# A change to a kernel

A Trainium2 kernel in raw Bass. Each change is traced through the code before it is run; then its result is given, and at the end why.

## The inputs

From the reference program:

~~~python
kernel_name = 'mk_audio_tower_d2_tok_audfeat1024_r4_430b46'
~~~

The reference program's inputs, by name, type and shape:

~~~text
x: float32 [4, 128, 750]
L0_tok_W: float32 [256, 128]
L0_tok_b: float32 [256]
L0_attn_Wq: float32 [256, 256]
L0_attn_Wk: float32 [256, 256]
L0_attn_Wv: float32 [256, 256]
L0_ffn_wq: float32 [256, 256]
L0_ffn_wk: float32 [256, 256]
L0_ffn_wv: float32 [256, 256]
L0_ffn_wo: float32 [256, 256]
L0_ffn_w1: float32 [256, 1024]
L0_ffn_w2: float32 [1024, 256]
L0_ffn_w3: float32 [256, 1024]
L0_ffn_attn_norm_w: float32 [256]
L0_ffn_ff_norm_w: float32 [256]
L0_ffn_moe_norm_w: float32 [256]
L0_ffn_router_w: float32 [256, 8]
L0_ffn_ew1: float32 [8, 256, 256]
L0_ffn_ew2: float32 [8, 256, 256]
L0_ffn_ew3: float32 [8, 256, 256]
L1_attn_Wqkv: float32 [256, 768]
L1_attn_Wout: float32 [256, 256]
L1_ffn_w1: float32 [1024, 256]
L1_ffn_b1: float32 [1024]
L1_ffn_w2: float32 [256, 1024]
L1_ffn_b2: float32 [256]
~~~

## The kernel

This version passes the check below. Parts that the changes do not touch are left out, as marked.

~~~python
from contextlib import ExitStack
import concourse.bass as bass
from concourse import mybir
import numpy as np
F32 = mybir.dt.float32
F32R = mybir.dt.float32r
BF16 = mybir.dt.bfloat16
U32 = mybir.dt.uint32
ACT = mybir.ActivationFunctionType
ALU = mybir.AluOpType
AX_X = mybir.AxisListType.X
P = 128
B, C_IN, T = 4, 128, 750
D, KC = 256, 2
# ... lines 15 to 28 left out
    def at(self, i, k=None):
# ... lines 30 to 46 left out
class Memory:
# ... lines 48 to 50 left out
    def sb(self, name, shape, dt):
        return self.stack.enter_context(self.nc.sbuf_tensor(name, shape, dt))
    def ps(self, name, shape):
        return self.stack.enter_context(self.nc.psum_tensor(name, shape, F32))
    def sem(self, name):
        return self.keep.enter_context(self.nc.semaphore(name))
# ... lines 57 to 60 left out
class Trips:
    def __init__(self, steps, length, units):
        def order(*batches):
# ... lines 64 to 66 left out
            for _, (name, w, args) in sorted(found, key=lambda x: x[0]):
# ... lines 68 to 70 left out
        assert all(-length <= at < 2 * length for at, _ in steps)
        self.before, n_before = order(1)
# ... lines 73 to 75 left out
        self.after, n_after = order(-1)
# ... lines 77 to 79 left out
    def number(self, t, place):
        return (0, self.starts[t] + place) if isinstance(t, int) else (t, self.at_1 + place)
# ... lines 82 to 100 left out
def stage_tok_attn(nc, keep, io, h, ident, identb):
    with ExitStack() as stack:
# ... lines 103 to 126 left out
        prod = m.sb("a_prod", [P, 4, T], F32)
        rot = m.sb("a_rot", [P, 2, KC, T], F32)
        qk_hi = m.sb("a_qk_hi", [P, 2, KC, T], F32R)
        qk_lo = m.sb("a_qk_lo", [P, 2, KC, T], F32R)
        v_hi = m.sb("a_v_hi", [TT, NT, D], F32R)
        v_lo = m.sb("a_v_lo", [TT, NT, D], F32R)
        neg_max = m.sb("a_neg_max", [TT, NT], F32)
        denom = m.sb("a_denom", [TT, NT], F32)
        rden = m.sb("a_rden", [TT, NT], F32)
        probs = m.sb("a_probs", [TT, 2, T], F32)
        pT_hi = m.sb("a_pT_hi", [TT, 2, NT, TT], F32R)
        pT_lo = m.sb("a_pT_lo", [TT, 2, NT, TT], F32R)
        ps = m.ps("a_ps", [P, 8, BANK])
# ... lines 140 to 146 stand in the diff
        set_hi = m.sem("a_set_hi")
        set_lo = m.sem("a_set_lo")
        set_scale = m.sem("a_set_scale")
        set_const = m.sem("a_set_const")
        steps = [(EMA_AT - NT, ("ema", ())), (NORM_AT - NT, ("norm", ()))]
        steps += over(TOK_AT - NT, NORM_AT - NT - 0.01, [("tok", (g,)) for g in range(3)])
        steps += over(UT_AT - NT, QK_AT - NT, [("uT", (g,)) for g in range(len(UT))])
        steps += over(QK_AT - NT, QK_BY - NT, [("qk", (n, ec, s)) for n in range(2) for s in range(2) for ec in range(KC)])
        steps += [(QK_BY - NT, ("rotate", ()))] + over(CUT_AT - NT, CUT_BY - NT, [("cut", (s, n)) for s in range(2) for n in range(2)])
        steps += over(5 + WEIGH_AT - NT + 0.01, V_BY, [("v", (g,)) for g in range(3)])
        for i in range(NT):
            steps += [(i, ("scores", (i,))), (i + TURN_AT, ("turn", (i,))), (i + WEIGH_AT, ("weigh", (i,)))]
        trips = Trips(steps, NT, {"tok", "uT", "qk", "v", "weigh"})
# ... lines 160 to 164 left out
        def at(name, t, which, k=None):
# ... lines 166 to 177 left out
        block = stack.enter_context(nc.Block())
        loads = 16 * 11
        @block.sync
        def _(sp):
            sp.dma_start(wt_raw[:], io["L0_tok_W"].rearrange("(c p) d -> p c d", p=P)).then_inc(load, 16)
            sp.dma_start(x_sb[:], io["x"].rearrange("b c t -> c b t")).then_inc(load, 16)
            for n, name in enumerate(("L0_attn_Wq", "L0_attn_Wk")):
                sp.dma_start(w_raw[:, n], io[name].rearrange("(p c) d -> p c d", c=KC)).then_inc(load, 16)
            sp.dma_start(w_raw[:, 2], io["L0_attn_Wv"].rearrange("(c p) d -> p c d", p=P)).then_inc(load, 16)
            for k in range(2):
                sp.dma_start(bias[:, k], io["L0_tok_b"].rearrange("(a d) -> a d", a=1).to_broadcast([TT, D]))\
                  .then_inc(load, 16)
            sp.dma_start(cos[:], io["cos_one"]).then_inc(load, 16)
            sp.dma_start(sin[:], io["sin_one"]).then_inc(load, 16)
            sp.dma_start(mask[:], io["mask_next"]).then_inc(load, 16)
            sp.dma_start(half[:], io["minus_half"]).then_inc(load, 16)
        @block.tensor
        def _(pe):
            pe.wait_ge(load, loads)
# ... lines 197 to 211 left out
            def step(t, kind, which, args, p):
# ... lines 213 to 248 left out
                elif kind == "scores":
                    (i,) = args
                    pe.wait_ge(c["qk_lo"].sem, at("qk_lo", t, which, 2 if width(i) < HALF else 4))
                    if i >= 2 or not (isinstance(t, int) and t == 0):
# ... lines 253 to 284 left out
        @block.scalar
        def _(act):
# ... lines 287 to 290 left out
            def step(t, kind, which, args, p):
# ... lines 292 to 310 left out
                elif kind == "scores":
                    (i,) = args
                    act.wait_ge(c["neg_max"].sem, at("neg_max", t, which, i + 1))
                    if i >= 2 or not (isinstance(t, int) and t == 0):
# ... lines 315 to 317 left out
                elif kind == "turn":
                    (i,) = args
                    act.wait_ge(c["pT_mm"].sem, at("pT_mm", t, which, i + 1))
                    if i >= 2 or not (isinstance(t, int) and t == 0):
# ... lines 322 to 327 left out
        @block.gpsimd
        def _(pool):
            keep.shared.start(pool, c)
            pool.memset(decay[:], 0.9).then_inc(set_const, 1)
            pool.wait_ge(load, loads)
            pool.tensor_scalar(w_raw[:, 0], w_raw[:, 0], float(D) ** -0.5, None, ALU.mult).then_inc(set_scale, 1)
            def step(t, kind, which, args, p):
                if kind == "norm":
                    pool.wait_ge(c["ve"].sem, at("ve", t, which))
                    pool.tensor_tensor(rstd[:], rstd[:], half[:], ALU.pow).then_inc(c["rstd"].sem, 1)
                elif kind == "rotate":
                    for n in range(2):
                        pool.wait_ge(c["rope_mul"].sem, at("rope_mul", t, which, 8 * n + 8))
                        if n == 0:
                            pool.wait_ge(c["qk_lo"].sem, at("qk_lo", t, which, 0))
                        pool.tensor_tensor(rot[:, n, 0], prod[:, 0], prod[:, 1], ALU.subtract)\
                            .then_inc(c["rope_sum"].sem, 1)
                        pool.tensor_tensor(rot[:, n, 1], prod[:, 2], prod[:, 3], ALU.add)\
                            .then_inc(c["rope_sum"].sem, 1)
            trips.run(pool, step)
        @block.vector
        def _(dve):
            dve.wait_ge(set_wT, 1)
            dve.tensor_scalar(tok_wT[:], ps[:, 0, 0:D], 0.5, None, ALU.mult)
# ... lines 352 to 356 left out
            dve.wait_ge(set_const, 1)
            def step(t, kind, which, args, p):
# ... lines 359 to 361 left out
                if kind == "ema":
                    rows = x_sb[:, t + which, :]
                    dve.tensor_scalar(xs[:], rows, 0.1, None, ALU.mult).then_inc(c["xs"].sem, 1)
                    dve.wait_ge(c["xs"].sem, at("xs", t, which))
                    dve.tensor_tensor_scan(fwd[:], decay[:], xs[:], x_sb[:, t + which, 0:1], ALU.mult, ALU.add)\
                       .then_inc(c["scan"].sem, 1)
                    dve.tensor_tensor_scan(bwd[:, ::-1], decay[:], xs[:, ::-1], x_sb[:, t + which, T - 1:T], ALU.mult,
# ... lines 369 to 380 left out
                elif kind == "norm":
# ... lines 382 to 388 left out
                    for i in range(NT):
                        dve.tensor_scalar(u[:, i], h[:, tile_no(t, which, i), :], mv[:, i, 0:1], rstd[:, i:i + 1],
                                          ALU.subtract, ALU.mult).then_inc(c["u"].sem, 1)
# ... lines 392 to 401 left out
                elif kind == "qk":
# ... lines 403 to 406 left out
                    for k, table in (((0, cos), (2, sin)), ((1, sin), (3, cos)))[ec]:
                        dve.tensor_tensor(prod[:, k, s0:s1], ps[:, bank, 0:s1 - s0], table[:, s0:s1], ALU.mult)\
# ... lines 409 to 439 left out
                elif kind == "weigh":
# ... lines 441 to 443 left out
                    dve.scalar_tensor_tensor(h[:, tile, :], ps[:TT, bank, 0:D], rden[:, i:i + 1], h[:, tile, :],
                                             ALU.mult, ALU.add).then_inc(c["h_upd"].sem, 1)
# ... lines 446 to 450 left out
H, HD = 16, 16
HG = 4
GROUPS = H // HG
SLOTS = ((0, 0), (0, 1), (1, 0), (1, 1), (0, 2), (2, 0))
STACK = len(SLOTS) * HD
ROWS = STACK + 3
E_N = 8
WINDOW = 128
def stage_heads(nc, keep, io, h, ident, identb, local, route=None, scratch=None):
    L = "d" if local else "b"
    with ExitStack() as stack:
# ... lines 462 to 465 left out
        mask_w = 2 * TT + 2 if local else TT
# ... lines 467 to 471 left out
        one = m.sb(f"{L}_one", [P, 1], F32)
# ... lines 473 to 479 left out
        q_st = m.sb(f"{L}_q_st", [ROWS, H, T], BF16)
        k_st = m.sb(f"{L}_k_st", [ROWS, H, T], BF16)
        v_ext = m.sb(f"{L}_v_ext", [TT, NT, H, 2 * HD], F32)
# ... lines 483 to 487 left out
        pw = 2 * TT + 2 if local else T
# ... lines 489 to 495 left out
        if local:
# ... lines 497 to 526 left out
        for i in range(NT):
            if local:
# ... lines 529 to 541 left out
            whole = min(pw, T - j * TT)
            for c0 in range(0, whole, BANK // TT * TT):
                n = min(BANK // TT * TT, whole - c0)
                nh = max(1, min(HG, BANK // n))
                for h0 in range(0, HG, nh):
                    seconds.append((j, h0, nh, n, c0))
        N_SEC = len(seconds)
        load = m.sem(f"{L}_load")
        set_w = m.sem(f"{L}_set_w")
        set_hi = m.sem(f"{L}_set_hi")
        set_const = m.sem(f"{L}_set_const")
        SIDE = (2, 3, 6, 7)
        NS = len(SIDE)
# ... lines 555 to 562 stand in the diff
                for k, (jj, h0, nh, n, c0) in enumerate(seconds):
                    if jj == j:
                        steps.append((at_col, ("second", (g, k))))
                        at_col += nh * (n + TT)
                if j >= 1:
                    steps.append((at_col, ("weigh", (g, j - 1))))
                    at_col += HG * min(pw, T - (j - 1) * TT)
            steps.append((at_col, ("weigh", (g, NT - 1))))
            at_col += HG * TT
            return [(g + 0.999 * a / at_col, s) for a, s in steps] + [(g + 0.9995, ("weighed", (g,)))]
        rows_out = []
        for i in range(NT + 2):
            rows_out += [(name, (i - lag,)) for name, lag in (("back", 0), ("oT", 1), ("wo", 2)) if 0 <= i - lag < NT]
        steps_of_batch = []
        if not local:
            steps_of_batch += [(GROUPS + ROWS_OUT_BY, ("rms", ()))]
            steps_of_batch += over(GROUPS + ROWS_OUT_BY, GROUPS + NORMED_BY,
                                   [(name, (i,)) for name in ("hd", "hdT") for i in range(NT)])
            steps_of_batch += [(KEEP_AT - GROUPS + 0.001, ("keep", ()))]
        steps_of_batch += over(GROUPS, GROUPS + ROWS_OUT_BY, rows_out)
        steps_of_batch += [(FRONT_AT - GROUPS, ("norm", ()))]
        steps_of_batch += over(FRONT_AT + 0.14 - GROUPS, FRONT_AT + 0.30 - GROUPS, [("uT", (k,)) for k in range(len(UT))])
        for n in range(2):
            t0 = FRONT_AT + 0.36 - GROUPS + 0.35 * n
            steps_of_batch += over(t0, t0 + 0.30, [("qk", (n, ec, s)) for s in range(2) for ec in range(KC)])
            steps_of_batch += [(t0 + 0.33, ("cut", (n,)))]
        if not local:
            steps_of_batch += over(FRONT_AT + 1.1 - GROUPS, FRONT_AT + 1.2 - GROUPS, [("router", ()), ("route", ())])
        steps_of_batch += [(-4e-4 + 1e-4 * k, ("v", (k,))) for k in range(3)]
        for g in range(GROUPS):
            steps_of_batch += weigh_group(g)
            t0 = g - 1 - AHEAD
            steps_of_batch += over(t0, t0 + FIRSTS_BY, [("first", (g, k)) for k in range(len(firsts))])
            steps_of_batch += [(t0 + FIRSTS_BY, ("maxima", (g,)))]
            steps_of_batch += over(t0 + TURN_AT, t0 + TURN_AT + 0.04, [("turn", (g, k)) for k in range(2)])
            steps_of_batch += [(t0 + MAX_IN_AT, ("max_in", (g,)))]
        trips = Trips(steps_of_batch, GROUPS, {"uT", "qk", "router", "v", "first", "turn", "back", "oT", "wo", "hdT"})
        assert trips.per % NS == 0
        SPLITS = 1 if local else KC * 2
        LOADS = len(SLOTS) * (4 if local else 2)
# ... lines 603 to 611 left out
        def at(name, t, which, k=None):
# ... lines 613 to 623 left out
        with ExitStack() as inner:
            raw = pv_sb[:].rearrange("p g t -> p (g t)")[:, 0:3 * KC * D].rearrange("p (n k e) -> p n k e", n=3, k=KC)
            rawp = o_full[:].rearrange("p (n k) e -> p n k e", k=KC)
            names = ("L0_ffn_wq", "L0_ffn_wk", "L0_ffn_wv")
            block = inner.enter_context(nc.Block())
            n_loads = 16 * (9 if local else 10)
            @block.sync
            def _(sp):
                for n in range(3):
                    src = io["L1_attn_Wqkv"][:, n * D:(n + 1) * D] if local else io[names[n]]
                    sp.dma_start(raw[:, n], src.rearrange("(k p) e -> p k e", p=P)).then_inc(load, 16)
                src = io["L1_attn_Wout" if local else "L0_ffn_wo"]
                sp.dma_start(wo[:], src.rearrange("(k p) e -> p k e", p=P)).then_inc(load, 16)
                sp.dma_start(mask_q[:], io["mask_window_q" if local else "mask_causal_q"]).then_inc(load, 16)
                sp.dma_start(mask_k[:], io["mask_window_k" if local else "mask_causal_k"]).then_inc(load, 16)
                sp.dma_start(half[:], io["minus_half"]).then_inc(load, 16)
                if local:
                    sp.dma_start(cos[:], io["cos_heads"]).then_inc(load, 16)
                    sp.dma_start(sin[:], io["sin_heads"]).then_inc(load, 16)
                else:
                    sp.dma_start(r_raw[:], io["L0_ffn_router_w"].rearrange("(k p) e -> p k e", p=P)).then_inc(load, 16)
                    sp.dma_start(norm_w[:], io["L0_ffn_attn_norm_w"].rearrange("(a d) -> a d", a=1)
# ... lines 646 to 668 stand in the diff
                    act.wait_ge(set_w, n + 1)
                    act.activation(w_hi[:, n], rawp[:, n], ACT.Copy).then_inc(set_hi, 1)
                if not local:
                    act.wait_ge(load, n_loads)
# ... lines 673 to 678 stand in the diff
                if not local:
                    dve.wait_ge(set_hi, 4)
                    dve.tensor_tensor(r_lo[:], r_raw[:], r_hi[:].bitcast(F32), ALU.subtract)
        block = stack.enter_context(nc.Block())
        @block.sync
        def _(sp):
            def load_group(t, g):
                if not (isinstance(t, int) and t == -1):
                    sp.wait_ge(c["sec_mm"].sem, at("sec_mm", t, 0, (g + 1) * N_SEC))
                for n, dst in enumerate((q_st, k_st)):
                    for s, slot in enumerate(SLOTS):
                        src = scratch["parts"][n, slot[n]]
                        heads = slice(g * HG, (g + 1) * HG)
                        if local:
                            src = src.rearrange("(a h f) t -> a f h t", a=2, h=H)
                            for a in range(2):
                                r0 = s * HD + a * (HD // 2)
                                sp.dma_start(dst[r0:r0 + HD // 2, heads], src[a][:, heads])\
                                  .then_inc(c[f"stacked{g}"].sem, 16)
                        else:
                            src = src.rearrange("(h d) t -> d h t", d=HD)
                            sp.dma_start(dst[s * HD:(s + 1) * HD, heads], src[:, heads])\
                              .then_inc(c[f"stacked{g}"].sem, 16)
            def step(t, kind, which, args, p):
                if kind == "uT" and args[0] == len(UT) - 1 and not local:
# ... lines 704 to 707 left out
                elif kind == "cut":
# ... lines 709 to 717 left out
                    if n == 1:
                        sp.wait_ge(c["parts_out"].sem, at("parts_out", t, which))
                        for g in range(GROUPS if isinstance(t, int) and t == -1 else 2):
                            load_group(t, g)
                elif kind == "weighed" and args[0] >= 2 and not (isinstance(t, int) and t == B - 1):
# ... lines 723 to 730 left out
            if not local:
# ... lines 732 to 734 left out
        @block.tensor
        def _(pe):
# ... lines 737 to 740 left out
            def step(t, kind, which, args, p):
# ... lines 742 to 776 left out
                elif kind == "first":
# ... lines 778 to 782 left out
                    for k in range(per):
                        hh = g * HG + h0 + k
                        out = ps[:TT, bank, k * n:(k + 1) * n]
                        mm = pe.matmul(out, q_st[0:STACK, hh, i * TT:(i + 1) * TT], k_st[0:STACK, hh, k0:k0 + n],
                                       start=True, stop=True)
                        if local:
# ... lines 789 to 796 left out
                    t0, t1 = ((0, 4), (4, 6))[k]
                    if k == 0:
                        pe.wait_ge(c["neg_part"].sem, at("neg_part", t, which, 4 * (g + 1)))
                    bank = side(t, p)
                    for i in range(t0, t1):
                        mm = pe.matmul(ps[:3 * HG, bank, (i - t0) * TT:(i - t0 + 1) * TT],
                                       neg_part[:, i].rearrange("p k h -> p (k h)"), identb[:TT, :TT],
                                       start=True, stop=True)
                    mm.then_inc(c["unit_mm"].sem, 1)
                elif kind == "second":
                    g, k = args
                    x = g * N_SEC + k
                    j, h0, nh, n, c0 = seconds[k]
                    if x >= SEC_BANKS or not (isinstance(t, int) and t == 0):
# ... lines 811 to 816 stand in the diff
                        q0 = j * TT + c0
                        mm = pe.matmul(out, k_st[0:ROWS, hh, j * TT:(j + 1) * TT], q_st[0:ROWS, hh, q0:q0 + n],
                                       start=True, stop=True)
                        if c0 == 0:
                            w = min(mask_w, n)
                            mm = pe.matmul(out[:, 0:w], identb[:TT, :TT], mask_k[:, 0:w], start=False, stop=True,
                                           skip_group_check=True)
                    mm.then_inc(c["sec_mm"].sem, 1)
                elif kind == "weigh":
                    g, j = args
                    last = g * N_SEC + max(k for k, s in enumerate(seconds) if s[0] == j)
                    pe.wait_ge(c["exp"].sem, at("exp", t, which, last + 1))
                    if g == 0:
                        pe.wait_ge(c["v"].sem, at("v", t, which, j // 2 + 1))
                    if j == 0 and (g >= 1 or not (isinstance(t, int) and t == 0)):
                        pe.wait_ge(c["pv_sb"].sem, at("pv_sb", t, which, g))
                    q0, q1 = j * TT, min(T, j * TT + pw)
                    for bank, (s0, s1) in enumerate(SEGS):
# ... lines 835 to 838 left out
                        for e in range(HG):
                            mm = pe.matmul(ps[32 * e:32 * e + 32, 4 + bank, a0 - s0:a1 - s0],
                                           v_ext[:, j, g * HG + e, :],
# ... lines 842 to 877 left out
        @block.scalar
        def _(act):
            def step(t, kind, which, args, p):
                bank = bank_of(t, p)
                if kind == "uT":
# ... lines 883 to 885 left out
                    if k == 0 and not local:
# ... lines 887 to 890 left out
                elif kind == "qk" and not local:
# ... lines 892 to 898 left out
                elif kind == "cut" and local:
# ... lines 900 to 904 left out
                elif kind == "v":
                    act.wait_ge(c["unit_mm"].sem, unit_done(t, p))
                    for i in range(2):
                        a = act.activation(v_ext[:, 2 * args[0] + i, :, 0:HD],
                                           ps[:TT, bank, i * D:(i + 1) * D].rearrange("p (h d) -> p h d", d=HD),
# ... lines 910 to 918 left out
                elif kind == "max_in":
                    (g,) = args
                    act.wait_ge(c["negT"].sem, at("negT", t, which, 2 * g + 2))
                    for k in range(3):
                        act.dma_start(q_st[STACK + k:STACK + k + 1, g * HG:(g + 1) * HG, :],
                                      negT[k * HG:(k + 1) * HG]).then_inc(c["neg_in"].sem, 16)
                elif kind == "second":
# ... lines 926 to 935 left out
                    dst = probs[:, s % 2, h0:h0 + nh, c0:c0 + n]
                    act.activation(dst, second_out(x, unit), ACT.Exp).then_inc(c["exp"].sem, 1)
# ... lines 938 to 948 left out
                        act.activation(junk[:], hd[:, i], ACT.Square, accum_out=ss[:, i:i + 1])\
                           .then_inc(c["ss"].sem, 1)
                elif kind == "hdT":
                    (i,) = args
                    act.wait_ge(c["unit_mm"].sem, unit_done(t, p))
                    act.wait_ge(c[f"hdT_out{i % 2}"].sem, at("hdT_out0", t, which, 32 * (i // 2)))
                    act.activation(hdT_hi[:, i % 2].rearrange("p k q -> p (k q)"), ps[:, bank, 0:KC * TT],
                                   ACT.Copy).then_inc(c["hdT_hi"].sem, 1)
            trips.run(act, step)
        @block.gpsimd
        def _(pool):
            keep.shared.start(pool, c)
            def step(t, kind, which, args, p):
# ... lines 962 to 967 stand in the diff
                        pool.wait_ge(c["rope_mul"].sem, at("rope_mul", t, which, 8 * n + 8))
                        if n == 0:
                            pool.wait_ge(c["rest"].sem, at("rest", t, which, 0))
                        else:
                            pool.wait_ge(c["rest"].sem, at("rest", t, which, 1))
                        pool.tensor_tensor(rot[:, 0], prod[:, 0], prod[:, 1], ALU.subtract)\
                            .then_inc(c["rope_sum"].sem, 1)
                        pool.tensor_tensor(rot[:, 1], prod[:, 2], prod[:, 3], ALU.add).then_inc(c["rope_sum"].sem, 1)
                    pool.wait_ge(c["rest"].sem, at("rest", t, which, SPLITS * (n + 1)))
                    pool.tensor_tensor(part[1][:, n], rest[:], one[:].unsqueeze(2).to_broadcast([P, KC, T]),
                                       ALU.mult).then_inc(c["part1"].sem, 1)
                    pool.wait_ge(c["part1"].sem, at("part1", t, which, n + 1))
                    pool.tensor_tensor(part[2][:, n], rest[:], part[1][:, n], ALU.subtract).then_inc(c["part2"].sem, 1)
                elif kind == "rms":
                    pool.wait_ge(c["rms_ve"].sem, at("rms_ve", t, which))
                    pool.tensor_tensor(rms[:], rms[:], half[:], ALU.pow).then_inc(c["rms"].sem, 1)
            trips.run(pool, step)
        @block.vector
        def _(dve):
            def step(t, kind, which, args, p):
# ... lines 988 to 990 left out
                if kind == "keep":
                    if not (isinstance(t, int) and t == -1):
                        dve.tensor_copy(u_kept[:], u[:])
                elif kind == "norm":
# ... lines 995 to 1003 left out
                    for i in range(NT):
                        dve.tensor_scalar(u[:, i], h[:, tile_no(t, which, i), :], mv[:, i, 0:1], rstd[:, i:i + 1],
                                          ALU.subtract, ALU.mult).then_inc(c["u"].sem, 1)
# ... lines 1007 to 1016 left out
                elif kind == "qk" and local:
# ... lines 1018 to 1021 left out
                    for k, table in (((0, cos), (2, sin)), ((1, sin), (3, cos)))[ec]:
                        dve.tensor_tensor(prod[:, k, s0:s1], ps[:, bank, 0:s1 - s0], table[:, s0:s1], ALU.mult)\
# ... lines 1024 to 1037 left out
                elif kind == "cut" and local:
# ... lines 1039 to 1050 left out
                elif kind == "route":
# ... lines 1052 to 1056 left out
                    dve.tensor_tensor(r_prob[:], r_exp[:], r_inv[:].unsqueeze(2).to_broadcast([TT, NT, E_N]),
                                      ALU.mult).then_inc(c["r_prob"].sem, 1)
# ... lines 1059 to 1069 left out
                    for i in range(NT):
                        for k in range(2):
                            dve.tensor_scalar(pick[:, k, i], iota[:], top_f[:, i, k:k + 1], top_v[:, i, k:k + 1],
                                              ALU.is_equal, ALU.mult).then_inc(c["pick"].sem, 1)
# ... lines 1074 to 1076 left out
                elif kind == "first":
                    g, unit = args[0], firsts[args[1]]
                    i, seg, h0, per, k0, n, mc = unit
                    dst = (neg_b[:, i - 4] if seg else neg[:, i])[:, g * HG + h0:g * HG + h0 + per]
                    dve.tensor_reduce(dst, ps[:TT, bank, 0:per * n].rearrange("p (m n) -> p m n", n=n),
                                      AX_X, ALU.max, negate=True).then_inc(free_sem(t, p), 1)
                elif kind == "maxima":
# ... lines 1084 to 1089 left out
                    lo = 4 if not local else NT - 1
                    part_neg = neg[:, lo:NT, heads]
                    other = neg_b[:, :, heads] if not local else part_neg
# ... lines 1093 to 1116 left out
                elif kind == "back":
                    (i,) = args
                    rows = ps[:TT, bank, :].rearrange("p (h w) -> p h w", w=2 * HD)
                    dve.reciprocal(rden[:, i], rows[:, :, HD]).then_inc(c["rden"].sem, 1)
                    dve.wait_ge(c["rden"].sem, at("rden", t, which, i + 1))
                    dve.tensor_tensor(o[:, i].rearrange("p (h d) -> p h d", d=HD), rows[:, :, 0:HD],
                                      rden[:, i].unsqueeze(2).to_broadcast([TT, H, HD]), ALU.mult)\
# ... lines 1124 to 1126 left out
                elif kind == "wo" and local:
# ... lines 1128 to 1138 left out
                elif kind == "rms":
                    dve.wait_ge(c["ss"].sem, at("ss", t, which))
                    dve.tensor_scalar(rms[:], ss[:], 1.0 / D, LN_EPS, ALU.mult, ALU.add).then_inc(c["rms_ve"].sem, 1)
                elif kind == "hd":
# ... lines 1143 to 1146 left out
                    dve.scalar_tensor_tensor(hd[:, i], hd[:, i], rms[:, i:i + 1], norm_w[:], ALU.mult, ALU.mult)\
# ... lines 1148 to 1160 left out
            def rows_of(t):
                return u if isinstance(t, int) and t == B else u_kept
# ... lines 1163 to 1165 left out
E_H = 256
# ... lines 1167 to 1172 left out
def stage_experts(nc, keep, io, h, route, scratch):
    with ExitStack() as stack:
# ... lines 1175 to 1178 left out
        raw = [m.sb(f"c_raw{k}", [P, 3, KC, E_H], F32) for k in range(2)]
# ... lines 1180 to 1221 left out
        def skip(*_):
# ... lines 1223 to 1229 left out
        block = stack.enter_context(nc.Block())
        @block.sync
        def _(sp):
            def weights(e, par, dense):
                for k, name in enumerate(("1", "3", "2")):
                    if not dense:
                        src = io[f"L0_ffn_ew{name}"][bass.ds(e, 1), :, :].rearrange("a (k p) n -> p (a k) n", p=P)
                    elif name == "2":
                        s = e - E_N
                        src = io["L0_ffn_w2"][s * E_H:(s + 1) * E_H, :].rearrange("(k p) n -> p k n", p=P)
                    else:
                        s = e - E_N
                        src = io[f"L0_ffn_w{name}"][:, s * E_H:(s + 1) * E_H].rearrange("(k p) n -> p k n", p=P)
                    sp.dma_start(raw[par][:, k], src).then_inc(raw_in[par], 16)
            def rows(c, name, dst, sem):
                for k in range(2):
                    sp.dma_start(dst[:, k, :, c * CN:(c + 1) * CN].bitcast(F32),
# ... lines 1247 to 1266 left out
        @block.tensor
        def _(pe):
            def prepare(e, par):
                if isinstance(e, int) and e == 0:
                    pe.wait_ge(made_lo, 1)
            def head(par, c, n, dense):
                if isinstance(c, int):
                    pe.wait_ge(made_lo, n // NCH + 1 if isinstance(n, int) else next_expert[0] + 1)
                pe.wait_ge(hd_in if dense else x_in, c * 32 + 32)
                pe.wait_ge(gated, FIRST + n * 2)
                x = hdT if dense else uT
                for hc in range(2):
                    for k in range(2):
                        for kc in range(KC):
                            mm = split3(pe, ps[:, 2 * hc + k, 0:CN],
                                        [w[par][:, k, kc, hc * P:(hc + 1) * P] for w in (w_hi, w_lo)],
                                        [x[:, s, kc, bass.ds(c * CN, CN)] for s in range(2)], kc == 0, kc == KC - 1)
                    mm.then_inc(up_mm, 1)
            def tail(par, c, n, e, dense, final, opens):
                pe.wait_ge(gated_lo, FIRST + n * 2 + 2)
                pe.wait_ge(added, FIRST + n * 4)
                for i in range(CT):
                    for hc in range(2):
                        mm = split3(pe, ps[:TT, 4 + i, 0:D], [x[:, hc, i * TT:(i + 1) * TT] for x in (g_hi, g_lo)],
                                    [w[par][:, 2, hc, :] for w in (w_hi, w_lo)], hc == 0, hc == 1)
                    mm.then_inc(down_mm, 1)
            next_expert = [0]
            def note(e, par):
                next_expert[0] = e
            walk(pe, note, head, tail)
        @block.scalar
        def _(act):
            def prepare(e, par):
                act.wait_ge(raw_in[par], raw_count(e, par))
                if not (isinstance(e, int) and e == 0):
                    act.wait_ge(down_mm, FIRST + (e - 1) * (CT * NCH))
                act.activation(w_hi[par][:], raw[par][:], ACT.Copy).then_inc(made_hi, 1)
            def head(par, c, n, dense):
                for hc in range(2):
                    act.wait_ge(up_mm, n * 2 + hc + 1)
                    act.wait_ge(gated, FIRST + n * 2)
                    act.activation(act_a[:, hc], ps[:, 2 * hc, 0:CN], ACT.Silu).then_inc(silu, 1)
                for hc in range(2):
                    act.wait_ge(gated, FIRST + n * 2 + hc + 1)
                    act.wait_ge(down_mm, FIRST + n * CT)
                    act.activation(g_hi[:, hc], g[:, hc], ACT.Copy).then_inc(gated_hi, 1)
            def tail(par, c, n, e, dense, final, opens):
                if final is None:
                    return
                for i in range(CT):
                    act.wait_ge(added, FIRST + n * CT + i + 1)
                    act.wait_ge(sq, FIRST + c * CT + (final * NTILES + i))
                    act.activation(junk[:], tile_of(acc, c, i), ACT.Square, accum_out=column_of(ss, c, i))\
                       .then_inc(sq, 1)
            walk(act, prepare, head, tail)
        @block.gpsimd
        def _(pool):
            def prepare(e, par):
                pool.wait_ge(made_hi, e + 1)
                pool.tensor_tensor(w_lo[par][:], raw[par][:], w_hi[par][:].bitcast(F32), ALU.subtract)\
                    .then_inc(made_lo, 1)
            def head(par, c, n, dense):
                for hc in range(2):
                    pool.wait_ge(gated_hi, n * 2 + hc + 1)
                    pool.tensor_tensor(g_lo[:, hc], g[:, hc], g_hi[:, hc].bitcast(F32), ALU.subtract)\
                        .then_inc(gated_lo, 1)
            def tail(par, c, n, e, dense, final, opens):
                if final is None:
                    return
                pool.wait_ge(ve, c + (final * NCH + 1))
                pool.tensor_tensor(rms_p[:], rms_p[:], half[:, 0:CT], ALU.pow).then_inc(rms_ok, 1)
            for sem in (gated, added, gated_lo, down_mm, sq):
                pool.sem_inc(sem, FIRST)
            pool.wait_ge(const_in, 48)
            pool.memset(acc[:], 0.0).then_inc(zeroed, 1)
            pool.wait_ge(zeroed, 1)
            walk(pool, prepare, head, tail)
        @block.vector
        def _(dve):
            def head(par, c, n, dense):
                for hc in range(2):
                    dve.wait_ge(silu, n * 2 + hc + 1)
                    dve.wait_ge(gated_lo, FIRST + n * 2)
                    dve.tensor_tensor(g[:, hc], act_a[:, hc], ps[:, 2 * hc + 1, 0:CN], ALU.mult).then_inc(gated, 1)
            def tail(par, c, n, e, dense, final, opens):
                for i in range(CT):
# ... lines 1353 to 1359 left out
                    else:
                        dve.scalar_tensor_tensor(a, out, route[:, c * CT + i, bass.ds(e, 1)], a, ALU.mult, ALU.add)\
                           .then_inc(added, 1)
                if final is not None:
                    dve.wait_ge(sq, FIRST + c * CT + (final * NTILES + CT))
                    dve.tensor_scalar(rms_p[:], ss[:, bass.ds(c * CT, CT)], 1.0 / D, LN_EPS, ALU.mult, ALU.add)\
                       .then_inc(ve, 1)
                    dve.wait_ge(rms_ok, c + (final * NCH + 1))
                    for i in range(CT):
                        dve.scalar_tensor_tensor(t[:, i], tile_of(acc, c, i), rms_p[:, i:i + 1], norm_w[:, final],
                                                 ALU.mult, ALU.mult).then_inc(scaled, 1)
# ... lines 1371 to 1380 left out
def stage_quantised(nc, keep, io, h, ident):
    with ExitStack() as stack:
# ... lines 1383 to 1420 left out
        block = stack.enter_context(nc.Block())
        @block.sync
        def _(sp):
            sp.dma_start(w1, io["L1_ffn_w1"].rearrange("(p c) d -> p c d", c=FC)).then_inc(loaded, 16)
            sp.dma_start(w2, io["L1_ffn_w2"].rearrange("(c p) f -> p c f", p=P)).then_inc(loaded, 16)
            sp.dma_start(b1[:], io["L1_ffn_b1"].rearrange("(p c) -> p c", c=FC)).then_inc(loaded, 16)
            sp.dma_start(b2[:], io["L1_ffn_b2"].rearrange("(a d) -> a d", a=1).to_broadcast([TT, D])).then_inc(loaded, 16)
            sp.dma_start(half[:], io["minus_half"]).then_inc(loaded, 16)
        @block.gpsimd
        def _(pool):
            reduce_max = bass.bass_isa.ReduceOp.max
            def over_rows(k, src):
                pool.partition_all_reduce(top[:, k:k + 1], src, P, reduce_max).then_inc(topped, 1)
            for sem, first in ((gelu, GELU_FIRST), (added, ADDED_FIRST), (down_mm, FIRST)):
                pool.sem_inc(sem, first)
            pool.memset(peak_p[:], 0.0).then_inc(zero_p, 1)
            pool.wait_ge(loaded, 80)
            for b in range(B):
                cols = slice(b * NT, (b + 1) * NT)
                pool.wait_ge(agg, (b + 1) * NT)
                pool.tensor_scalar(rstd[:, cols], mv[:, cols, 1], LN_EPS, None, ALU.add).then_inc(ve, 1)
                pool.wait_ge(ve, b + 1)
                pool.tensor_tensor(rstd[:, cols], rstd[:, cols], half[:], ALU.pow).then_inc(rstd_ok, 1)
            for k in (W1, W2):
                pool.wait_ge(peaked, k + 1)
                over_rows(k, peak[:, k:k + 1])
            pool.wait_ge(peaked, U + 1)
            over_rows(U, peak_p[:])
            pool.wait_ge(peaked, HID + 1)
            over_rows(HID, peak[:, 2:3])
            pool.wait_ge(b2_scaled, 1)
            for c2 in range(NCH // 2):
                rows = h[:, c2 * 2 * CT:(c2 + 1) * 2 * CT, :]
                pool.tensor_tensor(rows, rows, b2s[:].unsqueeze(1).to_broadcast([TT, 2 * CT, D]), ALU.add)\
                    .then_inc(b2_added, 1)
        @block.scalar
        def _(act):
            for k, w in ((W1, w1), (W2, w2)):
                act.wait_ge(scaled, k + 1)
                act.activation(w, w, ACT.Copy, scale=inv[:, k:k + 1], bias=ROUND).then_inc(w_shift, 1)
            for n in range(8):
                act.wait_ge(w_turned, n + 1)
                src = ps[:, n % 4, :].rearrange("p (c q) -> p c q", q=P)
                dst = w1T[:, n // 2, 4 * (n % 2):4 * (n % 2) + 4, :] if n < 4 else \
                    w2T[:, 2 * (n - 4):2 * (n - 4) + 2, :].rearrange("p c (k q) -> p (c k) q", q=P)
                act.activation(dst, src, ACT.Copy).then_inc(w_ready, 1)
            act.wait_ge(scaled, U + 1)
            for c in range(NCH):
                rows = u[:, c * CT:(c + 1) * CT, :]
                act.activation(rows, rows, ACT.Copy, scale=inv[:TT, U:U + 1], bias=ROUND).then_inc(u_shift, 1)
            act.wait_ge(biased, 1)
            with act.Fori(0, NCH) as c:
                for k in range(FC):
                    act.wait_ge(up_mm, c * FC + k + 1)
                    act.activation(hid[:, k, bass.ds(c * CN, CN)], ps[:, k, 0:CN], ACT.Gelu,
                                   scale=out_scale[:, 0:1], bias=b1s[:, k:k + 1]).then_inc(gelu, 1)
            act.wait_ge(scaled, HID + 1)
            with act.Fori(0, NCH) as c:
                rows = hid[:, :, bass.ds(c * CN, CN)]
                act.activation(rows, rows, ACT.Copy, scale=inv[:, HID:HID + 1], bias=ROUND).then_inc(q_shift, 1)
        @block.tensor
        def _(pe):
# ... lines 1483 to 1522 left out
        @block.vector
        def _(dve):
# ... lines 1525 to 1530 left out
            def scale_of(k):
                dve.wait_ge(topped, k + 1)
                col = slice(k, k + 1)
                link(dve.tensor_scalar(scale[:, col], top[:, col], MIN_RANGE, 1.0 / QP, ALU.max, ALU.mult))
# ... lines 1535 to 1541 left out
            for b in range(B):
                dve.wait_ge(rstd_ok, b + 1)
                for i in range(b * NT, (b + 1) * NT):
                    dve.tensor_scalar(u[:, i], h[:, i, :], mv[:, i, 0:1], rstd[:, i:i + 1], ALU.subtract, ALU.mult)\
# ... lines 1546 to 1563 left out
            link(dve.tensor_tensor(out_scale[:, 0:1], scale[:, W1:W1 + 1], scale[:, U:U + 1], ALU.mult))
            dve.tensor_scalar(b1s[:], b1[:], out_scale[:, 0:1], None, ALU.mult).then_inc(biased, 1)
# ... lines 1566 to 1585 left out
            link(dve.tensor_tensor(out_scale[:, 1:2], scale[:, W2:W2 + 1], scale[:, HID:HID + 1], ALU.mult))
            dve.tensor_scalar(b2s[:], b2[:], out_scale[:TT, 1:2], None, ALU.mult).then_inc(b2_scaled, 1)
# ... lines 1588 to 1591 left out
            def add(c2, par):
                dve.wait_ge(b2_added, c2 + 1)
                for i in range(CT):
                    tile = c2 * 8 + (par * CT + i)
                    dve.wait_ge(down_mm, FIRST + c2 * 8 + (par * CT + i + 1))
                    dve.scalar_tensor_tensor(h[:, tile, :], ps[:TT, 4 * par + i, 0:D], out_scale[:TT, 1:2],
                                             h[:, tile, :], ALU.mult, ALU.add).then_inc(added, 1)
# ... lines 1599 to 1607 left out
def audio_tower(nc, io, out):
    with ExitStack() as stack:
# ... lines 1610 to 1615 left out
        with nc.Block() as block:
            @block.gpsimd
            def _(pool):
                for k, t in enumerate((ident, identb)):
                    pool.memset(t[:], 0.0).then_inc(ready, 1)
                    pool.wait_ge(ready, 2 * k + 1)
                    pool.affine_select(out=t[:], in_=t[:], compare_op=ALU.not_equal, fill=1.0, base=0,
                                       pattern=[[-1, P]], channel_multiplier=1).then_inc(ready, 1)
                pool.wait_ge(ready, 4)
        route = keep.sb("route", [TT, NTILES, E_N], F32)
        scratch = {name: nc.dram_tensor(f"scratch_{name}", (2, P, KC, B * T), F32, kind="Internal").ap()
                   for name in ("uT", "hdT")}
        scratch["parts"] = nc.dram_tensor("scratch_parts", (2, 3, D, T), BF16, kind="Internal").ap()
# ... lines 1629 to 1633 left out
        with nc.Block() as block:
            @block.sync
            def _(sp):
                sp.dma_start(out.rearrange("b (i p) d -> p (b i) d", p=TT), h[:].rearrange("p (b i) d -> p (b i) d", b=B))\
                  .then_inc(stored, 16)
                sp.wait_ge(stored, 16)
def shape_constants():
# ... lines 1641 to 1646 left out
    freq = (np.float32(1.0) / np.power(np.float32(10000.0), np.arange(HD // 2, dtype=np.float32) / np.float32(HD // 2)))
# ... lines 1648 to 1664 left out
def kernel(**inputs):
# ... lines 1666 to 1671 left out
    for name, a in (dict(inputs) | shape_constants()).items():
        a = _np.ascontiguousarray(a)
        arrays[f"in_{name}_dram"] = a
        io[name] = nc.dram_tensor(f"in_{name}_dram", a.shape, _mybir.dt.from_np(a.dtype), kind="ExternalInput").ap()
# ... lines 1676 to 1680 left out
~~~

## The check

Each version is built for the chip and then run in the instruction-level simulator with its race detector on. The run must end, and the outputs must be finite and agree with the reference within bounds. A version can fail by a data race, a semaphore race, a deadlock, NaN or inf, wrong values, a read of memory that it has not written, or a refusal by the build. The simulator fills memory that was never written with NaN and refuses most reads of bytes that still belong to an earlier tile.

## Change 1, to the kernel above

~~~diff
--- before.py
+++ after.py
@@ -140,7 +140,7 @@
         HALF = T // 2 + T // 2 % 2
         HALVES = ((0, HALF), (HALF, T))
         UT = ((0, 2), (2, 4), (4, 5), (5, 6))
-        EMA_AT, TOK_AT, NORM_AT, UT_AT, QK_AT, QK_BY, CUT_AT, CUT_BY = 0.268, 0.4, 1.196, 1.4, 1.9, 5.116, 5.05, 5.6
+        EMA_AT, TOK_AT, NORM_AT, UT_AT, QK_AT, QK_BY, CUT_AT, CUT_BY = 0.268, 0.4, 1.196, 1.4, 1.9, 5.116, 5.003, 5.6
         TURN_AT, WEIGH_AT, V_BY = 1.367, 2.091, 1.8
         load = m.sem("a_load")
         set_wT = m.sem("a_set_wT")
@@ -555,8 +555,8 @@
         UT = ((0, 2), (2, 4), (4, 6)) if local else ((0, 2), (2, 4), (4, 5), (5, 6))
         HALF = T // 2 + T // 2 % 2
         HALVES = ((0, HALF), (HALF, T))
-        AHEAD, FIRSTS_BY, TURN_AT, MAX_IN_AT = (0.383, 0.701, 1.0, 1.15) if local else (0.25, 0.60, 0.783, 0.90)
-        FRONT_AT, KEEP_AT, ROWS_OUT_BY, NORMED_BY = (0.0, -0.11, 1.388, 0.09) if local else (1.487, 1.421, 0.95, 1.337)
+        AHEAD, FIRSTS_BY, TURN_AT, MAX_IN_AT = (0.383, 0.701, 1.0, 1.15) if local else (0.226, 0.60, 0.783, 0.943)
+        FRONT_AT, KEEP_AT, ROWS_OUT_BY, NORMED_BY = (0.0, -0.051, 1.388, 0.037) if local else (1.487, 1.439, 0.976, 1.337)
         def weigh_group(g):
             steps, at_col = [], 0
             for j in range(NT):
@@ -646,23 +646,6 @@
                                  .to_broadcast([TT, D])).then_inc(load, 16)
                     sp.dma_start(iota[:], io["expert_iota"]).then_inc(load, 16)
                 sp.wait_ge(load, n_loads)
-            @block.gpsimd
-            def _(pool):
-                pool.wait_ge(load, n_loads)
-                for n in range(3):
-                    for k in range(KC):
-                        src, dst = raw[:, n, k], rawp[:, n, k]
-                        if local and n < 2:
-                            src = src.rearrange("p (h a f) -> p a h f", a=2, f=HD // 2)
-                            dst = dst.rearrange("p (a h f) -> p a h f", a=2, f=HD // 2)
-                        mm = pool.tensor_scalar(dst, src, float(HD) ** -0.5 if n == 0 else 1.0, None, ALU.mult)
-                    mm.then_inc(set_w, 1)
-                pool.memset(one[:], 1.0)
-                pool.memset(v_ext[:], 0.0).then_inc(set_const, 1)
-                pool.wait_ge(set_const, 1)
-                pool.memset(k_st[96:ROWS], 1.0).then_inc(set_const, 1)
-                pool.wait_ge(set_const, 2)
-                pool.memset(v_ext[:, :, :, HD:HD + 1], 1.0).then_inc(set_const, 1)
             @block.scalar
             def _(act):
                 for n in range(3):
@@ -673,6 +656,16 @@
                     act.activation(r_hi[:], r_raw[:], ACT.Copy).then_inc(set_hi, 1)
             @block.vector
             def _(dve):
+                dve.memset(one[:], 1.0)
+                dve.wait_ge(load, n_loads)
+                for n in range(3):
+                    for k in range(KC):
+                        src, dst = raw[:, n, k], rawp[:, n, k]
+                        if local and n < 2:
+                            src = src.rearrange("p (h a f) -> p a h f", a=2, f=HD // 2)
+                            dst = dst.rearrange("p (a h f) -> p a h f", a=2, f=HD // 2)
+                        mm = dve.tensor_scalar(dst, src, float(HD) ** -0.5 if n == 0 else 1.0, None, ALU.mult)
+                    mm.then_inc(set_w, 1)
                 for n in range(3):
                     dve.wait_ge(set_hi, n + 1)
                     dve.tensor_tensor(w_lo[:, n], rawp[:, n], w_hi[:, n].bitcast(F32), ALU.subtract)
@@ -811,6 +804,8 @@
                         pe.wait_ge(c["exp"].sem, at("exp", t, which, x - SEC_BANKS + 1))
                     if k == 0:
                         pe.wait_ge(c["neg_in"].sem, at("neg_in", t, which, 48 * (g + 1)))
+                    if x == 0 and isinstance(t, int) and t == 0:
+                        pe.wait_ge(set_const, 3)
                     for e in range(nh):
                         hh = g * HG + h0 + e
                         out = ps[:TT, x % SEC_BANKS, e * n:(e + 1) * n]
@@ -962,6 +957,13 @@
                 if kind == "norm":
                     pool.wait_ge(c["ve"].sem, at("ve", t, which))
                     pool.tensor_tensor(rstd[:], rstd[:], half[:], ALU.pow).then_inc(c["rstd"].sem, 1)
+                    if isinstance(t, int) and t == -1:
+                        pool.memset(v_ext[:, :, :, HD:2 * HD], 0.0).then_inc(set_const, 1)
+                        pool.wait_ge(set_const, 1)
+                        pool.memset(v_ext[:, :, :, HD:HD + 1], 1.0).then_inc(set_const, 1)
+                        pool.wait_ge(set_const, 2)
+                        pool.memset(k_st[STACK:ROWS], 1.0).then_inc(set_const, 1)
+                        pool.wait_ge(set_const, 3)
                 elif kind == "cut":
                     (n,) = args
                     if local:
~~~

### Trace

1. The diff, in order.
 - Token-attention stage: `CUT_AT` 5.05 → 5.003. This moves the `cut` steps, which concern `qk_hi`, `qk_lo` and `rot`.
 - Heads stage, non-local: `AHEAD` 0.25 → 0.226, `MAX_IN_AT` 0.90 → 0.943, `KEEP_AT` 1.421 → 1.439, `ROWS_OUT_BY` 0.95 → 0.976.
 - Local: `KEEP_AT` and `NORMED_BY` change.
 - Inner block: the gpsimd body goes (`raw` → `rawp` scaling, `set_w`, memsets of `one`, `v_ext`, `k_st`, `set_const`). The vector body gains the scaling and `one`.
 - PE `second` gains `pe.wait_ge(set_const, 3)` at `x == 0`, t = 0.
 - Pool `norm` at t = -1 gains three memsets.

2. `CUT_AT`. Is a `cut` moved across a step that it depends on? In the trip frame the nearby steps are scores(5) at 5, weigh(3) at 3+2.091 = 5.091, rotate at 5.116 and turn(4) at 5.367. The span's start, 5.003, stays after scores(5), which reads the old `qk_hi`/`qk_lo`. The helper `over` is left out. Under start-spaced placement the four cuts go from 5.05, 5.1875, 5.325, 5.4625 to 5.003, 5.152, 5.302, 5.451. Under that placement the first is before rotate in both versions. It is cut(0,0), n = 0, and pool's rotate gives n = 0 as soon as `rope_mul` reaches 8; pool's only earlier step is norm. Under midpoint placement the first becomes 5.078, still n = 0, and the qk steps end by 4.915. So the engine that blocks in cut(0,0) waits for a producer whose own needs are already issued. The cut's body is not shown.

3. Non-local firsts and maxima. first(g) runs from g-1.226 to g-0.626, maxima at g-0.626, turn from g-0.443 to g-0.403, max_in at g-0.283, second(g) from g. The order first, maxima, turn, max_in, second is kept, and max_in(g) still precedes first(g+1) at g-0.226. For g = 0, firsts begin at trip place 2.774, while cut(1), which issues the loads, is at 1.487+0.36+0.35+0.33 = 2.527. Group 2 is loaded at weighed(2), 2.9995, and its firsts come at 0.774 of the next trip; group 3 at 3.9995 against 1.774. Every load comes before its reader in the common order.
 Could max_in overwrite `q_st` rows 96 to 98 that an older second still reads? For g = 0 it runs at place 3.717, and group 0's seconds end near 1. Its chain negT → unit_mm → neg_part → firsts places it behind reloaded rows, and `load_group` waits `sec_mm` at (g+1)*N_SEC. That closes it.

4. `KEEP_AT` and `ROWS_OUT_BY`. Rows of the previous batch end by 0.976, rms there, hd and hdT up to 1.337, keep at 1.440, norm at 1.487. keep must follow the last use of `u_kept` and precede the overwrite of `u`: 1.337 < 1.440 < 1.487. The rows also end before weighed(0) at 0.9995, so `pv_sb` is still read earlier in the order than it is replaced. The local `KEEP_AT` and `NORMED_BY` are used only under `if not local`, hence have no effect. Step counts are unchanged, so `trips.per % NS == 0` holds as it did. All places lie within -4 to 8, which the Trips assertion permits.

5. Scaling on the vector engine. Which waits went with the removed block? `pool.wait_ge(load, n_loads)`, and the two set_const waits between memsets. The new vector code has `dve.wait_ge(load, n_loads)` before the first read of `raw`. For n = 0 it issues k = 0 and k = 1, and the second increments `set_w` to 1; ACT waits n+1, writes `w_hi`, increments `set_hi`; the vector engine then waits `set_hi` n+1. It has issued all three scalings (set_w = 3) before its first such wait, so no cycle arises. Only the last k carries the increment; the Trainium skill describes the VectorE queue as strict FIFO with each next op held by the drain, and the consumer waits on the later op's completion. For local n < 2 the pattern is p, a, h, f with 2, 16, 8: three free dims. Immediates 0.25 and 1.0 are legal and the values identical.

6. Does pool lose its guard on `half`, read by `pow`? The sync engine holds `sp.wait_ge(load, n_loads)` inside the block. Also, norm waits `ve`, incremented by the vector engine, which itself passed the load wait. Closed by `pool.wait_ge(c["ve"].sem, ...)`.

7. `one` is now written by the vector engine without an increment and read by pool in cut. Pool's norm first waits `ve`, from a much later vector op, with the set_hi round trips in between. So the memset is finished before pool reads it.

8. Moved memsets. norm sits at -4 (local) or -2.513, thus t = -1, the same integer trip that `keep` and `load_group` test. Pool does zero over columns 16:32 (inc 1), waits 1, ones over column 16 (inc 2), waits 2, `k_st[96:99]` (inc 3), waits 3. The overlapping pair is ordered by the wait on 1. The start partition 96 is the same as before.
 Who fills `v_ext[..., 0:HD]` now? ACT's v(k), k = 0..2, i = 0..1, writes tiles 0..5 completely, and weigh waits `c["v"]` at j//2+1. So dropping the zero fill there leaves nothing unwritten.

9. Do these memsets meet other accesses? Loads to `k_st` write rows 0:96 only; firsts read `k_st[0:STACK]`, 0:96. Even under coarse overlap, loads follow parts_out, hence pool's part1/part2 in cut, which pool issues after its wait on set_const 3. ACT's v at -0.0004 follows max_in(0), whose negT chain goes back to those loads. Everything is ordered behind the memsets.
 The first reads of rows 96:99 and of columns 16:32 are PE's second(0,0) and weigh(0,0) of t = 0. The new wait on 3 stands before second(0,0)'s matmuls, and later PE work follows in program order. Pool's memsets need only `ve`, which rests on h and the vector engine, not on PE, so the wait is met. The count of 3 is a maximum, with one incrementer, so no other increment can meet it.

10. PSUM: `side` and `free_sem` follow the place p from Trips, shared by all engines; a shift of times renumbers units on producer and consumer alike. Hidden waits using numeric offsets cannot be checked from the printed lines.

11. Weighing. No printed line yields a fault. The riskiest new access is PE's read of `k_st` row 96 onwards and of `v_ext` columns 16:32, initialised outside the setup block; `pe.wait_ge(set_const, 3)` closes it. The remaining risk is in hidden cut and row waits under the shifted order. The forecast is a pass.

Verdict before the run: it passes the check (chance of passing: 87 in 100).

### Result

The version passed the check.

## Why change 1 passed

A near version failed with a data race:

~~~text
RaceCondition: Serialization hazard (Pool instruction with Q7 core 6 writing SBUF partitions 96-111 then Pool instruction with Q7 core 0 writing SBUF partitions 96-111): the earlier instruction is Pool instruction #35 and engine Pool is only synchronized with Pool instructions through #34 when the current instruction issues; two Q7 cores both reading, or both writing, the same 16 SBUF partitions at the same time can corrupt data and hang the Pool engine (seen on trn2 hardware). Make the Pool engine wait for the earlier instruction's completion before it issues the current one.
Earlier instruction:
[cut]
~~~

From that version to this one:

~~~diff
--- before.py
+++ after.py
@@ -141,5 +141,5 @@
         HALVES = ((0, HALF), (HALF, T))
         UT = ((0, 2), (2, 4), (4, 5), (5, 6))
-        EMA_AT, TOK_AT, NORM_AT, UT_AT, QK_AT, QK_BY, CUT_AT, CUT_BY = 0.268, 0.4, 1.196, 1.4, 1.9, 5.116, 5.05, 5.6
+        EMA_AT, TOK_AT, NORM_AT, UT_AT, QK_AT, QK_BY, CUT_AT, CUT_BY = 0.268, 0.4, 1.196, 1.4, 1.9, 5.116, 5.003, 5.6
         TURN_AT, WEIGH_AT, V_BY = 1.367, 2.091, 1.8
         load = m.sem("a_load")
@@ -556,6 +556,6 @@
         HALF = T // 2 + T // 2 % 2
         HALVES = ((0, HALF), (HALF, T))
-        AHEAD, FIRSTS_BY, TURN_AT, MAX_IN_AT = (0.383, 0.701, 1.0, 1.15) if local else (0.25, 0.60, 0.783, 0.90)
-        FRONT_AT, KEEP_AT, ROWS_OUT_BY, NORMED_BY = (0.0, -0.11, 1.388, 0.09) if local else (1.487, 1.421, 0.95, 1.337)
+        AHEAD, FIRSTS_BY, TURN_AT, MAX_IN_AT = (0.383, 0.701, 1.0, 1.15) if local else (0.226, 0.60, 0.783, 0.943)
+        FRONT_AT, KEEP_AT, ROWS_OUT_BY, NORMED_BY = (0.0, -0.051, 1.388, 0.037) if local else (1.487, 1.439, 0.976, 1.337)
         def weigh_group(g):
             steps, at_col = [], 0
@@ -962,5 +962,7 @@
                         pool.wait_ge(set_const, 1)
                         pool.memset(v_ext[:, :, :, HD:HD + 1], 1.0).then_inc(set_const, 1)
+                        pool.wait_ge(set_const, 2)
                         pool.memset(k_st[STACK:ROWS], 1.0).then_inc(set_const, 1)
+                        pool.wait_ge(set_const, 3)
                 elif kind == "cut":
                     (n,) = args
~~~

The easiest place to break was pool's run of three memsets in `norm`. Two start at partition 0 (`v_ext`, 125 rows); the third, `k_st[STACK:ROWS]`, starts at 6*16 = 96 and covers three rows. Q7 cores are counted from the operand's start partition. So core 6 writes rows 96-111 for `v_ext`, while core 0 writes rows 96-98 for `k_st`. The bytes differ, but the SBUF partitions are the same. Pool program order does not hold core 0 until core 6 has finished; the GPSIMD skill page says consecutive Pool instructions are no barrier between cores. That two writers on the same 16 partitions form a hazard comes from the message.

`pool.wait_ge(set_const, 2)` closes this. The near version lacked it, and its message names core 6 then core 0 on 96-111, with #35 unfinished and sync only through #34. Likely #34 is the zero memset covered by the wait on 1, and #35 the `v_ext` ones memset. `pool.wait_ge(set_const, 3)` likewise keeps `k_st`'s core 0 apart from core 6 of the next 128-partition operation in `cut`. That line missing alone was not run. The two schedule hunks do not touch this pair.

On a chip. No chip run of this version is shown, and a pass in the simulator leaves that open.

The trace in hindsight. The forecast was right, but the trace did not reach the danger that the near version shows. Step 8 lists "waits 2" and "waits 3" and notes start partition 96, yet justifies only the overlapping `v_ext` pair by the wait on 1; which Q7 core writes rows 96-98 is never asked. The riskiest access it names, PE's read behind `pe.wait_ge(set_const, 3)`, is a real dependency and properly closed. Steps 2 and 10 rest on left-out lines: `over` and the `cut` body, and `side`, `free_sem` and other waits. Step 4's `u_kept` and `pv_sb` uses are partly unprinted as well. The pass settles the doubts over the shifted order for the simulator only.

To carry over. When Pool memsets with different start partitions are moved or put next to each other, map each one's cores from its own start partition, and require a completion wait wherever two different cores write the same 16 partitions, even if the buffers are different.
